# A change to a kernel

A Trainium2 kernel in raw Bass. Each change is traced through the code before it is run; then its result is given, and at the end why.

## The inputs

From the reference program:

~~~python
kernel_name = 'mk_dlrm_tower_d1_rec_r8_26dd7d'
~~~

The reference program's inputs, by name, type and shape:

~~~text
r_dense_features: float32 [512, 128]
ids: int32 [512, 26]
tbl_0: float32 [1250, 128]
tbl_1: float32 [1250, 128]
tbl_2: float32 [12500, 128]
tbl_3: float32 [1000, 128]
tbl_4: float32 [1000, 128]
tbl_5: float32 [1250, 128]
tbl_6: float32 [125000, 128]
tbl_7: float32 [1250, 128]
tbl_8: float32 [1000, 128]
tbl_9: float32 [1250, 128]
tbl_10: float32 [1000, 128]
tbl_11: float32 [1000, 128]
tbl_12: float32 [1250, 128]
tbl_13: float32 [12500, 128]
tbl_14: float32 [1000, 128]
tbl_15: float32 [1250, 128]
tbl_16: float32 [12500, 128]
tbl_17: float32 [1000, 128]
tbl_18: float32 [12500, 128]
tbl_19: float32 [1000, 128]
tbl_20: float32 [1000, 128]
tbl_21: float32 [12500, 128]
tbl_22: float32 [12500, 128]
tbl_23: float32 [12500, 128]
tbl_24: float32 [1000, 128]
tbl_25: float32 [1000, 128]
W_top1: float32 [607, 512]
b_top1: float32 [512]
W_top2: float32 [512, 256]
b_top2: float32 [256]
W_top3: float32 [256, 1]
~~~

## The kernel

This version passes the check below.

~~~python
from contextlib import ExitStack
import numpy as np
import concourse.bass as bass
from concourse import mybir
ALU = mybir.AluOpType
ACT = mybir.ActivationFunctionType
F32 = mybir.dt.float32
F32R = mybir.dt.float32r
BF16 = mybir.dt.bfloat16
I32 = mybir.dt.int32
P = 128
B = 512
D = 128
F = 26
N = F + 1
NPAD = 32
TILES = B // P
BANK = 512
H1, H2 = 512, 256
M1, M2 = H1 // P, H2 // P
ONEHOT_TABLES = [4, 10, 11, 19, 20, 24, 25, 3, 8, 14]
LOOKUP_FROM = [0] * 8 + [P, 2 * P]
V = 1000
CH = 8
CH_V = CH - 1
VP = V // CH
VP_A = VP // 16 * 16
NOH = len(ONEHOT_TABLES)
WHOLE = LOOKUP_FROM.count(0)
TABLE_RING = 4
WORK_RING = 2
ROWS_RING = 3
def is_gathered(f, t):
    return f not in ONEHOT_TABLES or t * P < LOOKUP_FROM[ONEHOT_TABLES.index(f)]
GATHERED = [f for f in range(F) if is_gathered(f, 0)]
SOURCES = [[f + 1 for f in GATHERED if is_gathered(f, t)] for t in range(TILES)]
GROUPS = [(t, s[i:i + 4]) for t, s in enumerate(SOURCES) for i in range(0, len(s), 4)]
AFTER_LOOKUP = [[]] + [[h - 1] for h in range(1, WHOLE)]
BEFORE_QUARTER = [7]
BEFORE_LOOP = [8, 9, 10]
AT_START = [[], [], [17]]
IN_MIDDLE = [[11], [14], []]
AT_END = [[12, 13], [15, 16], []]
ORDER = sum(AFTER_LOOKUP, []) + BEFORE_QUARTER + BEFORE_LOOP
for _t in range(TILES - 1):
    ORDER += AT_START[_t] + IN_MIDDLE[_t] + AT_END[_t]
assert ORDER == list(range(len(GROUPS)))
GROUPS_UP_TO = [sum(t <= tile for t, _ in GROUPS) for tile in range(TILES)]
WARM_UP = 14
HIGH, LOW = PARTS = range(2)
TRI = 3
TRIANGLE = []
_at = 0
for _i in range(0, N, TRI):
    TRIANGLE.append((_i, N - 1 - _i, _at))
    _at += TRI * (N - 1 - _i)
ZC = -(-_at // P)
ZUSED = _at
def runs(features):
    out = []
    for slot, n in enumerate(features):
        if out and out[-1][1] + out[-1][2] == n:
            out[-1][2] += 1
        else:
            out.append([slot, n, 1])
    return out
def weight_rows():
    first_row = [D + sum(N - 1 - a for a in range(i)) for i in range(N)]
    out = []
    for i, length, at in TRIANGLE:
        for u in range(TRI):
            row, z, left = first_row[i + u], at + u * length, N - 1 - (i + u)
            if out and out[-1][0] + out[-1][2] == row and out[-1][1] + out[-1][2] == z:
                out[-1][2] += left
            elif left > 0:
                out.append([row, z, left])
    cut = []
    for row, z, left in out:
        while left:
            k = min(left, P - z % P)
            cut.append((row, z, k))
            row, z, left = row + k, z + k, left - k
    return cut
def build(nc, dense_by_column, ids, ids_by_table, tables, w1, b1, w2, b2, w3, identity, table_rows, out):
    with ExitStack() as ctx:
        def sb(name, shape, dt):
            return ctx.enter_context(nc.sbuf_tensor(name, shape, dt))
        def sem(name):
            return ctx.enter_context(nc.semaphore(name))
        ident_sb = sb("ident_sb", [P, P], F32)
        row_id = sb("row_id", [P, CH], F32)
        minus_row_id = sb("minus_row_id", [P, 1], F32)
        distance = sb("distance", [VP, B], F32)
        ident = ident_sb[:, :]
        nothing = sb("nothing", [P, BANK], BF16)
        ids_sb = sb("ids_sb", [P, TILES, F], I32)
        dense_sb = sb("dense_sb", [D, B], F32)
        rows_sb = sb("rows_sb", [P, ROWS_RING, len(GATHERED), D], F32)
        xt = sb("xt", [P, B, NPAD], F32)
        table_sb = sb("table_sb", [VP, TABLE_RING, CH * D], F32)
        parts_sb = [sb(f"part{i}_sb", [VP, WORK_RING, CH * D], F32R) for i in PARTS]
        idrow = sb("idrow", [P, TABLE_RING, B], I32)
        onehot = sb("onehot", [VP, WORK_RING, CH, B], F32R)
        zz = sb("zz", [P, N + 1, NPAD], F32)
        z = sb("z", [P, ZC * P], F32)
        zt = sb("zt", [P, 2, ZC, P], F32)
        h1 = sb("h1", [P, 2, M1, P], F32)
        h2 = sb("h2", [P, 2, M2, P], F32)
        w1z = sb("w1z", [P, ZC, H1], F32)
        w1d = sb("w1d", [P, 3, H1], F32)
        w2_sb = sb("w2_sb", [P, M1, H2], F32)
        w3_sb = sb("w3_sb", [P, M2], F32)
        b1_sb = sb("b1_sb", [P, M1], F32)
        b2_sb = sb("b2_sb", [P, M2], F32)
        y_sb = sb("y_sb", [1, B], F32)
        def bank(name, banks=1):
            return ctx.enter_context(nc.psum_tensor(name, [P, banks, BANK], F32))
        ps_a = bank("ps_a", 2)
        ps_rows = bank("ps_rows", 2)
        ps_gram = bank("ps_gram", 2)
        ps_z = bank("ps_z")
        ps_h2 = bank("ps_h2")
        SPB = P // 4 // 2
        ids_landed = sem("ids_landed")
        ident_landed = sem("ident_landed")
        row_id_landed = sem("row_id_landed")
        dense_landed = sem("dense_landed")
        w1d_landed = sem("w1d_landed")
        w1z_landed = sem("w1z_landed")
        layers_landed = sem("layers_landed")
        idrow_landed = [sem(f"idrow_landed{i}") for i in range(TABLE_RING)]
        table_landed = [sem(f"table_landed{i}") for i in range(TABLE_RING)]
        group_landed = [sem(f"group_landed{g}") for g in range(len(GROUPS))]
        nothing_zeroed = sem("nothing_zeroed")
        w1z_zeroed = sem("w1z_zeroed")
        pads_zeroed = sem("pads_zeroed")
        w1d_summed = sem("w1d_summed")
        onehot_ready = sem("onehot_ready")
        last_onehot_ready = sem("last_onehot_ready")
        dense_copied = sem("dense_copied")
        row_id_negated = sem("row_id_negated")
        distance_ready = sem("distance_ready")
        part_ready = [sem(f"part{i}_ready") for i in PARTS]
        lookup_done = sem("lookup_done")
        lookup_copied = sem("lookup_copied")
        group_turned = sem("group_turned")
        group_copied = sem("group_copied")
        gram_done = sem("gram_done")
        blocks_turned = sem("blocks_turned")
        triangle_packed = sem("triangle_packed")
        z_turned = sem("z_turned")
        z_copied = sem("z_copied")
        h1_done = sem("h1_done")
        h1_low_ready = sem("h1_low_ready")
        h1_high_ready = sem("h1_high_ready")
        h2_done = sem("h2_done")
        h2_ready = sem("h2_ready")
        y_done = sem("y_done")
        y_copied = sem("y_copied")
        stored = sem("stored")
        def diagonal(i, length):
            flat, step = zz[:, :, :].rearrange("p m n -> p (m n)"), NPAD + 1
            first = i * step + 1
            return flat[:, first:first + TRI * step].rearrange("p (r l) -> p r l", r=TRI)[:, :, 0:length]
        W1Z = weight_rows()
        block = ctx.enter_context(nc.Block())
        @block.sync
        def _(sp):
            def load_table(h):
                s, f = h % TABLE_RING, ONEHOT_TABLES[h]
                if h >= TABLE_RING:
                    sp.wait_ge(lookup_done, h - TABLE_RING + 1)
                sp.dma_start(idrow[:, s, :], ids_by_table[f:f + 1, :].to_broadcast([P, B])).then_inc(idrow_landed[s], 16)
                rows = tables[f].rearrange("(p c) d -> p (c d)", c=CH)
                sp.dma_start(table_sb[0:VP_A, s, :], rows[0:VP_A, :]).then_inc(table_landed[s], 16)
                sp.dma_start(table_sb[VP_A:VP, s, :], rows[VP_A:VP, :]).then_inc(table_landed[s], 16)
            sp.dma_start(ids_sb[:, :, :], ids.rearrange("(t p) f -> p t f", p=P)).then_inc(ids_landed, 16)
            sp.dma_start(row_id[:, :], table_rows).then_inc(row_id_landed, 16)
            load_table(0)
            sp.dma_start(ident_sb[:, :], identity).then_inc(ident_landed, 16)
            sp.dma_start(dense_sb[:, :], dense_by_column).then_inc(dense_landed, 16)
            for h in range(1, TABLE_RING):
                load_table(h)
            sp.wait_ge(w1z_zeroed, 1)
            per_table = -(-len(W1Z) // (NOH - TABLE_RING))
            for h in range(TABLE_RING, NOH):
                load_table(h)
                if h == TABLE_RING:
                    sp.dma_start(w1d[:, 0, :], w1[0:D, :]).then_inc(w1d_landed, 16)
                    sp.dma_start(w1d[:, 1, :], w1[w1.shape[0] - D:, :]).then_inc(w1d_landed, 16)
                first = (h - TABLE_RING) * per_table
                for row, at, count in W1Z[first:first + per_table]:
                    sp.dma_start(w1z[at % P:at % P + count, at // P, :], w1[row:row + count, :]).then_inc(w1z_landed, 16)
            sp.dma_start(w2_sb[:, :, :], w2.rearrange("(m p) n -> p m n", p=P)).then_inc(layers_landed, 16)
            with nc.allow_non_contiguous_dma(reason="biases and the last layer's weights: a value per partition"):
                sp.dma_start(w3_sb[:, :], w3.rearrange("(m p) o -> p (m o)", p=P)).then_inc(layers_landed, 16)
                sp.dma_start(b1_sb[:, :], b1.rearrange("(m p) -> p m", p=P)).then_inc(layers_landed, 16)
                sp.dma_start(b2_sb[:, :], b2.rearrange("(m p) -> p m", p=P)).then_inc(layers_landed, 16)
            sp.wait_ge(y_copied, TILES)
            sp.dma_start(out.rearrange("b o -> o b"), y_sb[:, :]).then_inc(stored, 16)
            sp.wait_ge(stored, 16)
        @block.gpsimd
        def _(pool):
            pool.wait_ge(ids_landed, 16)
            for g, (t, features) in enumerate(GROUPS):
                if t >= ROWS_RING and t != GROUPS[g - 1][0]:
                    pool.wait_ge(group_turned, GROUPS_UP_TO[t - ROWS_RING])
                for n in features:
                    f = n - 1
                    pool.indirect_dma_start(
                        rows_sb[:, t % ROWS_RING, GATHERED.index(f), :], None, tables[f],
                        bass.IndirectOffsetOnAxis(ids_sb[:, t, f:f + 1], 0),
                    ).then_inc(group_landed[g], 16)
        @block.tensor
        def _(pe):
            def lookup(h, parts=PARTS):
                w, lo = h % WORK_RING, LOOKUP_FROM[h]
                if HIGH in parts and h >= 2:
                    pe.wait_ge(lookup_copied, h - 1)
                for part in parts:
                    pe.wait_ge(part_ready[part], h + 1)
                    for c in range(CH):
                        if part == HIGH and c < CH_V:
                            pe.wait_ge(onehot_ready, CH_V * h + c + 1)
                        elif part == HIGH:
                            pe.wait_ge(last_onehot_ready, h + 1)
                        last = pe.matmul(ps_a[:, h % 2, lo:], parts_sb[part][:, w, c * D:(c + 1) * D],
                                         onehot[:, w, c, lo:], start=(part == HIGH and c == 0),
                                         stop=(part == LOW and c == CH - 1))
                if LOW in parts:
                    last.then_inc(lookup_done, 1)
            def turn_group(g):
                t, features = GROUPS[g]
                if g >= 2:
                    pe.wait_ge(group_copied, g - 1)
                if g == 0:
                    pe.wait_ge(ident_landed, 16)
                pe.wait_ge(group_landed[g], 16 * len(features))
                for slot, n in enumerate(features):
                    last = pe.transpose(ps_rows[:, g % 2, slot * P:(slot + 1) * P],
                                        rows_sb[:, t % ROWS_RING, GATHERED.index(n - 1), :], ident)
                last.then_inc(group_turned, 1)
            def gram(t, quarter):
                if quarter == 0:
                    pe.wait_ge(group_copied, GROUPS_UP_TO[t])
                    if t == 0:
                        pe.wait_ge(dense_copied, 1)
                    pe.wait_ge(lookup_copied, sum(lo < (t + 1) * P for lo in LOOKUP_FROM))
                    pe.wait_ge(pads_zeroed, t + 1)
                    if t:
                        pe.wait_ge(blocks_turned, t)
                for b in range(quarter * 8, quarter * 8 + 8):
                    k, s = b // SPB, b % SPB
                    for j in range(4):
                        x = xt[:, t * P + 32 * j + b, :]
                        last = pe.matmul(ps_gram[32 * j:32 * j + 32, k, s * N:(s + 1) * N], x, x[:, 0:N],
                                         start=True, stop=True)
                if quarter == 3:
                    last.then_inc(gram_done, 1)
            def turn_z(t):
                pe.wait_ge(triangle_packed, t + 1 if t < TILES - 1 else t + 2)
                if t:
                    pe.wait_ge(z_copied, t)
                for c in range(ZC):
                    last = pe.transpose(ps_z[:, 0, c * P:(c + 1) * P], z[:, c * P:(c + 1) * P], ident)
                last.then_inc(z_turned, 1)
            def layer1_dense(t):
                if t == 0:
                    pe.wait_ge(w1d_summed, 1)
                    pe.wait_ge(lookup_copied, NOH)
                else:
                    pe.wait_ge(h1_low_ready, t)
                    pe.wait_ge(h1_high_ready, t)
                for m in range(M1):
                    pe.matmul(ps_a[:, m // 2, (m % 2) * P:(m % 2 + 1) * P], w1d[:, 2, m * P:(m + 1) * P],
                              dense_sb[:, t * P:(t + 1) * P], start=(m % 2 == 0), stop=False, skip_group_check=True)
            def layer1_pairs(t, k):
                if k == 0:
                    if t == 0:
                        pe.wait_ge(w1z_landed, 16 * len(W1Z))
                    pe.wait_ge(z_copied, t + 1)
                for m in range(2 * k, 2 * k + 2):
                    for c in range(ZC):
                        last = pe.matmul(ps_a[:, k, (m % 2) * P:(m % 2 + 1) * P], w1z[:, c, m * P:(m + 1) * P],
                                         zt[:, t % 2, c, :], start=False, stop=(c == ZC - 1), skip_group_check=True)
                last.then_inc(h1_done, 1)
            def layer2(t, half):
                if half == 0:
                    pe.wait_ge(layers_landed, 64)
                    if t:
                        pe.wait_ge(y_copied, t)
                pe.wait_ge(h1_high_ready if half else h1_low_ready, t + 1)
                for k in range(half * M1 // 2, (half + 1) * M1 // 2):
                    for m in range(M2):
                        last = pe.matmul(ps_h2[:, 0, m * P:(m + 1) * P], w2_sb[:, k, m * P:(m + 1) * P], h1[:, t % 2, k, :],
                                         start=(k == 0 and m == 0), stop=(k == M1 - 1), skip_group_check=True)
                if half:
                    last.then_inc(h2_done, 1)
            def layer3(t):
                pe.wait_ge(h2_ready, t + 1)
                for k in range(M2):
                    last = pe.matmul(ps_h2[0:1, 0, H2:H2 + P], w3_sb[:, k:k + 1], h2[:, t % 2, k, :],
                                     start=(k == 0), stop=(k == M2 - 1))
                last.then_inc(y_done, 1)
            pe.wait_ge(nothing_zeroed, 1)
            for _ in range(WARM_UP):
                pe.matmul(ps_z[:, 0, :], nothing[:, 0:P], nothing[:, :], start=True, stop=True)
            for h in range(WHOLE):
                lookup(h)
                for g in AFTER_LOOKUP[h]:
                    turn_group(g)
            fill = [(h, part) for h in range(WHOLE, NOH) for part in PARTS]
            for quarter in range(4):
                if quarter == 3:
                    for g in BEFORE_QUARTER:
                        turn_group(g)
                gram(0, quarter)
                if fill:
                    h, part = fill.pop(0)
                    lookup(h, [part])
            assert not fill
            for g in BEFORE_LOOP:
                turn_group(g)
            layer1_dense(0)
            turn_z(0)
            for t in range(TILES - 1):
                for g in AT_START[t]:
                    turn_group(g)
                gram(t + 1, 0)
                layer1_pairs(t, 0)
                gram(t + 1, 1)
                for g in IN_MIDDLE[t]:
                    turn_group(g)
                layer1_pairs(t, 1)
                gram(t + 1, 2)
                layer2(t, 0)
                if t < TILES - 2:
                    layer2(t, 1)
                    gram(t + 1, 3)
                else:
                    gram(t + 1, 3)
                    layer2(t, 1)
                if t < TILES - 2:
                    layer3(t)
                for g in AT_END[t]:
                    turn_group(g)
                layer1_dense(t + 1)
                turn_z(t + 1)
                if t == TILES - 2:
                    layer3(t)
            t = TILES - 1
            layer1_pairs(t, 0)
            layer1_pairs(t, 1)
            layer2(t, 0)
            layer2(t, 1)
            layer3(t)
        BY_VECTOR = [len(TRIANGLE)] * (TILES - 1) + [len(TRIANGLE) - 4]
        @block.vector
        def _(dve):
            def zero_pads(t):
                dve.memset(xt[:, t * P:(t + 1) * P, N:NPAD], 0.0).then_inc(pads_zeroed, 1)
            dve.memset(nothing[:, :], 0.0).then_inc(nothing_zeroed, 1)
            dve.memset(w1z[:, :, :], 0.0).then_inc(w1z_zeroed, 1)
            zero_pads(0)
            dve.wait_ge(row_id_landed, 16)
            def prepare_lookup(h):
                s, w = h % TABLE_RING, h % WORK_RING
                dve.wait_ge(idrow_landed[s], 16 * (h // TABLE_RING + 1))
                if h >= WORK_RING:
                    dve.wait_ge(lookup_done, h - WORK_RING + 1)
                for c in range(CH_V):
                    dve.tensor_scalar(onehot[:, w, c, LOOKUP_FROM[h]:], idrow[0:VP, s, LOOKUP_FROM[h]:],
                                      row_id[0:VP, c:c + 1], None, ALU.is_equal).then_inc(onehot_ready, 1)
                dve.wait_ge(part_ready[HIGH], h + 1)
                dve.tensor_tensor(parts_sb[LOW][:, w, :], table_sb[:, s, :], parts_sb[HIGH][:, w, :].bitcast(F32),
                                  ALU.subtract).then_inc(part_ready[LOW], 1)
            for h in range(NOH):
                prepare_lookup(h)
            dve.memset(z[:, ZUSED:], 0.0)
            dve.wait_ge(w1d_landed, 32)
            dve.tensor_tensor(w1d[:, 2, :], w1d[:, 0, :], w1d[:, 1, :], ALU.add).then_inc(w1d_summed, 1)
            for t in range(1, TILES):
                zero_pads(t)
            for t in range(TILES):
                dve.wait_ge(gram_done, t + 1)
                if t:
                    dve.wait_ge(triangle_packed, t)
                dve.transpose(zz[:, 0:N, :], ps_gram[:, :, 0:SPB * N].rearrange("p k (s m) -> p m k s", m=N)) \
                   .then_inc(blocks_turned, 1)
                dve.wait_ge(blocks_turned, t + 1)
                if t:
                    dve.wait_ge(z_turned, t)
                for i, length, at in TRIANGLE[:BY_VECTOR[t]]:
                    last = dve.tensor_copy(
                        z[:, at:at + TRI * length].rearrange("p (r l) -> p r l", r=TRI),
                        diagonal(i, length))
                last.then_inc(triangle_packed, 1)
                dve.wait_ge(h1_done, 2 * (t + 1))
                if t == 0:
                    dve.wait_ge(layers_landed, 64)
                if t >= 2:
                    dve.wait_ge(h2_done, t - 1)
                for m in range(M1 // 2, M1):
                    last = dve.tensor_scalar(h1[:, t % 2, m, :], ps_a[:, 1, (m % 2) * P:(m % 2 + 1) * P],
                                             b1_sb[:, m:m + 1], 0.0, ALU.add, ALU.max)
                last.then_inc(h1_high_ready, 1)
        @block.scalar
        def _(act):
            def round_table(h):
                s, w = h % TABLE_RING, h % WORK_RING
                act.wait_ge(table_landed[s], 32 * (h // TABLE_RING + 1))
                if h >= WORK_RING:
                    act.wait_ge(lookup_done, h - WORK_RING + 1)
                act.copy(parts_sb[HIGH][:, w, :], table_sb[:, s, :]).then_inc(part_ready[HIGH], 1)
            def last_onehot(h):
                s, w, lo = h % TABLE_RING, h % WORK_RING, LOOKUP_FROM[h]
                act.wait_ge(idrow_landed[s], 16 * (h // TABLE_RING + 1))
                if h == 0:
                    act.wait_ge(row_id_negated, 1)
                else:
                    act.wait_ge(last_onehot_ready, h)
                act.activation(distance[:, lo:], idrow[0:VP, s, lo:], ACT.Abs, bias=minus_row_id[0:VP, :]) \
                   .then_inc(distance_ready, 1)
                if h >= WORK_RING:
                    act.wait_ge(lookup_done, h - WORK_RING + 1)
                act.wait_ge(distance_ready, h + 1)
                act.activation(onehot[:, w, CH - 1, lo:], distance[:, lo:], ACT.Relu, bias=1.0, scale=-1.0) \
                   .then_inc(last_onehot_ready, 1)
            def copy_lookup(h):
                act.wait_ge(lookup_done, h + 1)
                lo = LOOKUP_FROM[h]
                act.copy(xt[:, lo:, ONEHOT_TABLES[h] + 1], ps_a[:, h % 2, lo:]).then_inc(lookup_copied, 1)
            def copy_group(g):
                t, features = GROUPS[g]
                act.wait_ge(group_turned, g + 1)
                for slot, n, count in runs(features):
                    last = act.copy(
                        xt[:, t * P:(t + 1) * P, n:n + count],
                        ps_rows[:, g % 2, slot * P:(slot + count) * P].rearrange("p (n b) -> p b n", n=count))
                last.then_inc(group_copied, 1)
            def pack_triangle(t):
                act.wait_ge(blocks_turned, t + 1)
                if t:
                    act.wait_ge(z_turned, t)
                for i, length, at in TRIANGLE[BY_VECTOR[t]:]:
                    last = act.copy(z[:, at:at + TRI * length].rearrange("p (r l) -> p r l", r=TRI),
                                    diagonal(i, length))
                last.then_inc(triangle_packed, 1)
            def copy_z(t):
                act.wait_ge(z_turned, t + 1)
                if t >= 2:
                    act.wait_ge(h1_done, 2 * (t - 1))
                act.copy(zt[:, t % 2, :, :], ps_z[:, 0, 0:ZC * P].rearrange("p (c b) -> p c b", c=ZC)).then_inc(z_copied, 1)
            def relu1_low(t):
                act.wait_ge(h1_done, 2 * t + 1)
                if t == 0:
                    act.wait_ge(layers_landed, 64)
                if t >= 2:
                    act.wait_ge(h2_done, t - 1)
                for m in range(M1 // 2):
                    last = act.activation(h1[:, t % 2, m, :], ps_a[:, 0, m * P:(m + 1) * P], ACT.Relu, bias=b1_sb[:, m:m + 1])
                last.then_inc(h1_low_ready, 1)
            def relu2(t):
                act.wait_ge(h2_done, t + 1)
                if t >= 2:
                    act.wait_ge(y_done, t - 1)
                for m in range(M2):
                    last = act.activation(h2[:, t % 2, m, :], ps_h2[:, 0, m * P:(m + 1) * P], ACT.Relu, bias=b2_sb[:, m:m + 1])
                last.then_inc(h2_ready, 1)
            def copy_y(t):
                act.wait_ge(y_done, t + 1)
                act.copy(y_sb[:, t * P:(t + 1) * P], ps_h2[0:1, 0, H2:H2 + P]).then_inc(y_copied, 1)
            act.wait_ge(row_id_landed, 16)
            act.mul(minus_row_id[:, :], row_id[:, CH - 1:CH], -1.0).then_inc(row_id_negated, 1)
            for h in range(WORK_RING):
                last_onehot(h)
                round_table(h)
            act.wait_ge(dense_landed, 16)
            act.copy(xt[:, :, 0], dense_sb[:, :]).then_inc(dense_copied, 1)
            for h in range(NOH):
                copy_lookup(h)
                if h + WORK_RING < NOH:
                    round_table(h + WORK_RING)
                    last_onehot(h + WORK_RING)
                for g in AFTER_LOOKUP[h] if h < WHOLE else []:
                    copy_group(g)
                if h == WHOLE:
                    for g in BEFORE_QUARTER:
                        copy_group(g)
            for g in BEFORE_LOOP:
                copy_group(g)
            copy_z(0)
            for t in range(TILES - 1):
                for g in AT_START[t]:
                    copy_group(g)
                relu1_low(t)
                for g in IN_MIDDLE[t]:
                    copy_group(g)
                relu2(t)
                if t < TILES - 2:
                    copy_y(t)
                for g in AT_END[t]:
                    copy_group(g)
                if BY_VECTOR[t + 1] < len(TRIANGLE):
                    pack_triangle(t + 1)
                copy_z(t + 1)
                if t == TILES - 2:
                    copy_y(t)
            t = TILES - 1
            relu1_low(t)
            relu2(t)
            copy_y(t)
_INPUTS = ["ids"] + [f"tbl_{f}" for f in range(F)] + ["W_top1", "b_top1", "W_top2", "b_top2", "W_top3"]
def kernel(**inputs):
    import concourse.bacc as bacc
    from concourse.bass_utils import run_bass_kernel_spmd
    nc = bacc.Bacc("TRN2", target_bir_lowering=False, num_devices=1)
    arrays = {name: np.ascontiguousarray(inputs[name]) for name in _INPUTS}
    arrays["dense_by_column"] = np.ascontiguousarray(np.asarray(inputs["r_dense_features"]).T)
    arrays["ids_by_table"] = np.ascontiguousarray(np.asarray(inputs["ids"]).T)
    arrays["identity"] = np.eye(P, dtype=np.float32)
    arrays["table_rows"] = np.arange(P * CH, dtype=np.float32).reshape(P, CH)
    a = {name: nc.dram_tensor(name, x.shape, mybir.dt.from_np(x.dtype), kind="ExternalInput").ap()
         for name, x in arrays.items()}
    out = nc.dram_tensor("y", (B, 1), F32, kind="ExternalOutput").ap()
    build(nc, a["dense_by_column"], a["ids"], a["ids_by_table"], [a[f"tbl_{f}"] for f in range(F)],
          a["W_top1"], a["b_top1"], a["W_top2"], a["b_top2"], a["W_top3"], a["identity"], a["table_rows"], out)
    result = run_bass_kernel_spmd(nc, [arrays], core_ids=[0])
    return result.results[0]["y"]
~~~

## The check

Each version is built for the chip and then run in the instruction-level simulator with its race detector on. The run must end, and the outputs must be finite and agree with the reference within bounds. A version can fail by a data race, a semaphore race, a deadlock, NaN or inf, wrong values, a read of memory that it has not written, or a refusal by the build. The simulator fills memory that was never written with NaN and refuses most reads of bytes that still belong to an earlier tile.

## Change 1, to the kernel above

~~~diff
--- before.py
+++ after.py
@@ -147,6 +147,7 @@
         group_copied = sem("group_copied")
         gram_done = sem("gram_done")
         blocks_turned = sem("blocks_turned")
+        first_chunk_packed = sem("first_chunk_packed")
         triangle_packed = sem("triangle_packed")
         z_turned = sem("z_turned")
         z_copied = sem("z_copied")
@@ -162,6 +163,10 @@
             flat, step = zz[:, :, :].rearrange("p m n -> p (m n)"), NPAD + 1
             first = i * step + 1
             return flat[:, first:first + TRI * step].rearrange("p (r l) -> p r l", r=TRI)[:, :, 0:length]
+        def z_bank(t, c):
+            return ps_rows[:, 0, :] if t == TILES - 1 and c == 0 else ps_z[:, 0, :]
+        def h2_block(t, m):
+            return ps_rows[:, 1, 0:P] if t == TILES - 1 and m == M2 - 1 else ps_h2[:, 0, m * P:(m + 1) * P]
         W1Z = weight_rows()
         block = ctx.enter_context(nc.Block())
         @block.sync
@@ -257,12 +262,17 @@
                                          start=True, stop=True)
                 if quarter == 3:
                     last.then_inc(gram_done, 1)
-            def turn_z(t):
-                pe.wait_ge(triangle_packed, t + 1 if t < TILES - 1 else t + 2)
+            def turn_z(t, chunks):
+                if t < TILES - 1:
+                    pe.wait_ge(triangle_packed, t + 1)
+                elif 0 in chunks:
+                    pe.wait_ge(first_chunk_packed, 1)
+                else:
+                    pe.wait_ge(triangle_packed, t + 2)
                 if t:
                     pe.wait_ge(z_copied, t)
-                for c in range(ZC):
-                    last = pe.transpose(ps_z[:, 0, c * P:(c + 1) * P], z[:, c * P:(c + 1) * P], ident)
+                for c in chunks:
+                    last = pe.transpose(z_bank(t, c)[:, c * P:(c + 1) * P], z[:, c * P:(c + 1) * P], ident)
                 last.then_inc(z_turned, 1)
             def layer1_dense(t):
                 if t == 0:
@@ -274,16 +284,17 @@
                 for m in range(M1):
                     pe.matmul(ps_a[:, m // 2, (m % 2) * P:(m % 2 + 1) * P], w1d[:, 2, m * P:(m + 1) * P],
                               dense_sb[:, t * P:(t + 1) * P], start=(m % 2 == 0), stop=False, skip_group_check=True)
-            def layer1_pairs(t, k):
+            def layer1_pairs(t, k, chunks=range(ZC)):
                 if k == 0:
                     if t == 0:
                         pe.wait_ge(w1z_landed, 16 * len(W1Z))
-                    pe.wait_ge(z_copied, t + 1)
+                    pe.wait_ge(z_copied, t + 1 + (t == TILES - 1 and ZC - 1 in chunks))
                 for m in range(2 * k, 2 * k + 2):
-                    for c in range(ZC):
+                    for c in chunks:
                         last = pe.matmul(ps_a[:, k, (m % 2) * P:(m % 2 + 1) * P], w1z[:, c, m * P:(m + 1) * P],
                                          zt[:, t % 2, c, :], start=False, stop=(c == ZC - 1), skip_group_check=True)
-                last.then_inc(h1_done, 1)
+                if ZC - 1 in chunks:
+                    last.then_inc(h1_done, 1)
             def layer2(t, half):
                 if half == 0:
                     pe.wait_ge(layers_landed, 64)
@@ -296,9 +307,24 @@
                                          start=(k == 0 and m == 0), stop=(k == M1 - 1), skip_group_check=True)
                 if half:
                     last.then_inc(h2_done, 1)
+            def layer2_last():
+                t = TILES - 1
+                pe.wait_ge(y_copied, t)
+                for m in range(M2):
+                    for k in range(M1):
+                        if m == 0 and k == 0:
+                            pe.wait_ge(h1_low_ready, t + 1)
+                        if m == 0 and k == M1 // 2:
+                            pe.wait_ge(h1_high_ready, t + 1)
+                        last = pe.matmul(h2_block(t, m), w2_sb[:, k, m * P:(m + 1) * P], h1[:, t % 2, k, :],
+                                         start=(k == 0), stop=(k == M1 - 1))
+                    last.then_inc(h2_done, 1)
             def layer3(t):
-                pe.wait_ge(h2_ready, t + 1)
                 for k in range(M2):
+                    if t == TILES - 1:
+                        pe.wait_ge(h2_ready, M2 * t + k + 1)
+                    elif k == 0:
+                        pe.wait_ge(h2_ready, M2 * (t + 1))
                     last = pe.matmul(ps_h2[0:1, 0, H2:H2 + P], w3_sb[:, k:k + 1], h2[:, t % 2, k, :],
                                      start=(k == 0), stop=(k == M2 - 1))
                 last.then_inc(y_done, 1)
@@ -322,37 +348,44 @@
             for g in BEFORE_LOOP:
                 turn_group(g)
             layer1_dense(0)
-            turn_z(0)
+            turn_z(0, range(ZC))
             for t in range(TILES - 1):
                 for g in AT_START[t]:
                     turn_group(g)
-                gram(t + 1, 0)
-                layer1_pairs(t, 0)
-                gram(t + 1, 1)
-                for g in IN_MIDDLE[t]:
-                    turn_group(g)
-                layer1_pairs(t, 1)
-                gram(t + 1, 2)
-                layer2(t, 0)
                 if t < TILES - 2:
+                    gram(t + 1, 0)
+                    layer1_pairs(t, 0)
+                    gram(t + 1, 1)
+                    for g in IN_MIDDLE[t]:
+                        turn_group(g)
+                    layer1_pairs(t, 1)
+                    gram(t + 1, 2)
+                    layer2(t, 0)
                     layer2(t, 1)
                     gram(t + 1, 3)
+                    layer3(t)
+                    for g in AT_END[t]:
+                        turn_group(g)
+                    layer1_dense(t + 1)
+                    turn_z(t + 1, range(ZC))
                 else:
+                    layer1_pairs(t, 0)
+                    gram(t + 1, 0)
+                    gram(t + 1, 1)
+                    layer1_pairs(t, 1)
+                    gram(t + 1, 2)
                     gram(t + 1, 3)
+                    layer2(t, 0)
                     layer2(t, 1)
-                if t < TILES - 2:
-                    layer3(t)
-                for g in AT_END[t]:
-                    turn_group(g)
-                layer1_dense(t + 1)
-                turn_z(t + 1)
-                if t == TILES - 2:
+                    layer1_dense(t + 1)
+                    turn_z(t + 1, range(1))
+                    turn_z(t + 1, range(1, ZC))
                     layer3(t)
             t = TILES - 1
-            layer1_pairs(t, 0)
-            layer1_pairs(t, 1)
-            layer2(t, 0)
-            layer2(t, 1)
+            for chunks in (range(1), range(1, ZC)):
+                layer1_pairs(t, 0, chunks)
+                layer1_pairs(t, 1, chunks)
+            layer2_last()
             layer3(t)
         BY_VECTOR = [len(TRIANGLE)] * (TILES - 1) + [len(TRIANGLE) - 4]
         @block.vector
@@ -394,6 +427,8 @@
                     last = dve.tensor_copy(
                         z[:, at:at + TRI * length].rearrange("p (r l) -> p r l", r=TRI),
                         diagonal(i, length))
+                    if t == TILES - 1 and at < P <= at + TRI * length:
+                        last.then_inc(first_chunk_packed, 1)
                 last.then_inc(triangle_packed, 1)
                 dve.wait_ge(h1_done, 2 * (t + 1))
                 if t == 0:
@@ -446,11 +481,14 @@
                     last = act.copy(z[:, at:at + TRI * length].rearrange("p (r l) -> p r l", r=TRI),
                                     diagonal(i, length))
                 last.then_inc(triangle_packed, 1)
-            def copy_z(t):
-                act.wait_ge(z_turned, t + 1)
+            def copy_z(t, chunks=range(ZC)):
+                first, count = chunks[0], len(chunks)
+                act.wait_ge(z_turned, t + 1 + (first > 0))
                 if t >= 2:
                     act.wait_ge(h1_done, 2 * (t - 1))
-                act.copy(zt[:, t % 2, :, :], ps_z[:, 0, 0:ZC * P].rearrange("p (c b) -> p c b", c=ZC)).then_inc(z_copied, 1)
+                act.copy(zt[:, t % 2, first:first + count, :],
+                         z_bank(t, first)[:, first * P:(first + count) * P].rearrange("p (c b) -> p c b", c=count)) \
+                   .then_inc(z_copied, 1)
             def relu1_low(t):
                 act.wait_ge(h1_done, 2 * t + 1)
                 if t == 0:
@@ -461,12 +499,12 @@
                     last = act.activation(h1[:, t % 2, m, :], ps_a[:, 0, m * P:(m + 1) * P], ACT.Relu, bias=b1_sb[:, m:m + 1])
                 last.then_inc(h1_low_ready, 1)
             def relu2(t):
-                act.wait_ge(h2_done, t + 1)
                 if t >= 2:
                     act.wait_ge(y_done, t - 1)
                 for m in range(M2):
-                    last = act.activation(h2[:, t % 2, m, :], ps_h2[:, 0, m * P:(m + 1) * P], ACT.Relu, bias=b2_sb[:, m:m + 1])
-                last.then_inc(h2_ready, 1)
+                    act.wait_ge(h2_done, t + 1 + (m if t == TILES - 1 else 0))
+                    act.activation(h2[:, t % 2, m, :], h2_block(t, m), ACT.Relu, bias=b2_sb[:, m:m + 1]) \
+                       .then_inc(h2_ready, 1)
             def copy_y(t):
                 act.wait_ge(y_done, t + 1)
                 act.copy(y_sb[:, t * P:(t + 1) * P], ps_h2[0:1, 0, H2:H2 + P]).then_inc(y_copied, 1)
@@ -503,7 +541,11 @@
                     copy_group(g)
                 if BY_VECTOR[t + 1] < len(TRIANGLE):
                     pack_triangle(t + 1)
-                copy_z(t + 1)
+                if t < TILES - 2:
+                    copy_z(t + 1)
+                else:
+                    copy_z(t + 1, range(1))
+                    copy_z(t + 1, range(1, ZC))
                 if t == TILES - 2:
                     copy_y(t)
             t = TILES - 1
~~~

### Trace

1. Hunks in order.
- New semaphore `first_chunk_packed`.
- Helpers `z_bank` (ps_rows bank 0 for t=3, chunk 0, else ps_z) and `h2_block` (ps_rows bank 1 for t=3, m=1, else ps_h2).
- `turn_z` takes chunks, and z_turned rises twice at t=3.
- `layer1_pairs` takes chunks. Its z_copied wait grows, and h1_done is raised only with chunk 2.
- `layer2_last` is new and raises h2_done twice. `layer3` waits on h2_ready counted in twos.
- The PE loop is rewritten for t=2 and for the tail.
- DVE gains an increment inside the triangle loop.
- ACT: `copy_z` by chunks, `relu2` waiting and incrementing per m, and two `copy_z` calls at t=2.

2. Constants. TRIANGLE offsets and ends are 0-78, 78-147, 147-207, 207-258, 258-300, 300-333, 333-357, 357-372, 372-378. There are nine entries, so ZC=3 and BY_VECTOR[3]=5. GATHERED has 18 tables, and the sources per tile are 18, 17, 16, 16. That gives 5+5+4+4 = 18 groups, numbered 0..17.

3. `if t == TILES - 1 and at < P <= at + TRI * length`: only entry 1 qualifies (78 < 128 <= 147). One increment results, on a different instruction from the one carrying `triangle_packed` (entry 4). Does it cover entry 0 as well? The Trainium skill's PSUM page gives the VectorE queue as strict FIFO, and the increment is attached to an engine instruction, so it fires on that copy's completion, behind entry 0's. Chunk 0 reads z[0:128]. The later DVE copies write from 147 and ACT writes from 300, so no bytes overlap.

4. Is z free for tile 3's packing? DVE waits `z_turned, t` = 3 and ACT waits the same value. Increments 1..3 come from turn_z(0..2). Increment 4 needs first_chunk_packed, which follows DVE's own wait. ACT may see 4 instead of 3, but the increments all come from PE in order, so >=3 still implies turn_z(2) is done. The `triangle_packed` wait is 5 = four DVE increments plus one ACT increment, the full total.

5. turn_z(3, range(1)) writes ps_rows bank 0, columns 0:128. Who last read that bank? Group 16 used bank 0 and group 17 used bank 1. gram(3,0) executed `pe.wait_ge(group_copied, GROUPS_UP_TO[t])` = 18 earlier on PE, so both ACT reads are finished. The ident operand and the F32 dtypes are those used by the other transposes into ps_rows.

6. turn_z(3, range(1,3)) writes ps_z[128:384]. copy_z(2) read ps_z, and `z_copied, t` = 3 covers it. Meanwhile ACT may read ps_rows bank 0 for chunk 0, which is another bank. z_turned reaches 5.

7. ACT copy_z(3, range(1)): z_turned >= 4, and h1_done >= 4 so layer1_pairs(1) no longer reads zt slot 1. Shapes are [P,1,P] on both sides. copy_z(3, range(1,3)): first=1, z_turned >= 5, ps_z[:,128:384] as c=2, destination zt[:,1,1:3,:]. z_copied goes 4, then 5. PE reading zt chunk 0 during the second copy touches other bytes.

8. layer1_pairs(3, 0, range(1)) waits z_copied >= 4. With range(1,3) the wait is 3+1+1 = 5. The k=1 calls follow on the same PE queue. For t=0..2 the wait stays t+1.

Accumulation: layer1_dense(3) starts each ps_a bank with one start, then the order is chunk 0 for banks 0 and 1, then chunks 1 and 2 for each. No other start touches those banks, so has_written stays set. h1_done rises at the chunk-2 calls to 7 and 8. relu1_low(3) waits 7, after which PE writes only ps_a bank 1. DVE waits 8 for bank 1.

9. Removed code in the t=2 iteration: IN_MIDDLE[2] and AT_END[2] are empty, so no group is lost. Group 17 is still turned from AT_START[2].

Moved code: layer1_pairs(2,0) now precedes gram(3,0). It needs z_copied 3, given at the end of ACT's t=1 iteration. ACT first needs nothing of t=2 for that, so there is no cycle. The grams still wait blocks_turned 3 before writing ps_gram.

10. Deadlock walk from t=2.
- PE: pairs(2,0) gives h1_done 5, then gram 0 and 1, pairs(2,1) gives 6, gram 2 and 3 give gram_done 4. layer2(2,0) needs y_copied 2, given in iteration 1, and h1_low_ready 3. layer2(2,1) needs h1_high_ready 3, which DVE gives before it waits for gram_done 4. h2_done becomes 3.
- PE: layer1_dense(3) has its ready counts of 3. turn_z chunk 0 needs DVE entry 1, which needs blocks_turned 4 and z_turned 3: available.
- ACT: copy_group(17), relu1_low(2), relu2(2) (h2_done 3), pack_triangle(3), which gives triangle_packed 5 with DVE. PE then does turn_z chunks 1 and 2.
- ACT copies both parts and waits y_done 3 in copy_y(2). PE layer3(2) supplies it after h2_ready 6. No cycle appears.

11. h2_ready: relu2 raises it M2=2 times per tile, so after t=0,1,2 it is 2,4,6. layer3 waits 2(t+1) for t<3. For t=3 it waits 3*2+0+1 = 7 at k=0 and 8 at k=1. These match relu2(3), m=0 and m=1.
h2_done: 1,2,3, then layer2_last gives 4 and 5. relu2(3) waits 4+0 and 4+1. The older waits `h2_done, t - 1` reach at most 2 and still name layer2(0) and layer2(1).

12. layer2_last: `y_copied` 3 frees ps_h2, whose last reader was copy_y(2). At m=0, k=0 waits h1_low_ready 4 and k=2 waits h1_high_ready 4; m=1 follows in PE order. layers_landed was already waited for on PE. Start at k=0 clears only its own bank: ps_h2 for m=0 and ps_rows bank 1 for m=1. The second has held nothing live since group 17 was copied.

13. Bank overlap at the tail. ACT relu of m=0 reads ps_h2 while PE writes m=1 into ps_rows bank 1. ACT relu of m=1 reads ps_rows bank 1 while layer3 k=0 writes ps_h2, and that matmul waits h2_ready 7, so the ps_h2 read has ended. layer3's start clears bits in ps_h2, where block m=0 has already been consumed. Between layer3's k=0 and k=1 no other start touches ps_h2. copy_y(3) waits y_done 4. No same-bank pair remains unordered.

14. WAR on h1 and h2: h1 slot 1 is overwritten after h2_done >= 2, h2 slot 1 after y_done >= 2, which still precedes the first activation in relu2. For t<2 the slots are fresh.

15. Legality: the new matmul outputs are F32 PSUM, [P,128], each in one bank. The F32 activation reads PSUM and writes SBUF. `z_bank(...)[...]` slices a view again, as `x[:, 0:N]` does. No SBUF grows, and there is one more semaphore.

16. Weighing: no fault was found. The riskiest new access is the reuse of ps_rows banks 0 and 1 for tile 3. It is closed by `pe.wait_ge(group_copied, GROUPS_UP_TO[t])` in gram(3,0). Next is the early chunk-0 transpose, closed by the increment on entry 1. The expectation is that the version passes.

Verdict before the run: it passes the check (chance of passing: 93 in 100).

### Result

The version passed the check.

## Why change 1 passed

A near version failed with a data race:

~~~text
PsumBankConflict: PSUM bank conflict (core 0): PE WRITE(ps_h2) and the earlier Activation READ(ps_h2) both use PSUM bank 7, partitions 0-31, and nothing orders them: the earlier instruction is Activation instruction #68 and engine PE is only synchronized with Activation instructions through #67.
Prior Instruction I-1740 : ACT Activation wait:S[h2_done]>=1 out=[dt.float32@h2_set+128:[[512, 128], [1, 128]]] in=[dt.float32@ps_h2_set+128:[[512, 128], [1, 128]], dt.float32@b2_sb_set+1:[[2, 128], [1, 1]], 1, 0] func=ActivationFunctionType.Relu  update:S[h2_ready]++1
[cut]
~~~

From that version to this one:

~~~diff
--- before.py
+++ after.py
@@ -322,5 +322,8 @@
             def layer3(t):
                 for k in range(M2):
-                    pe.wait_ge(h2_ready, M2 * t + k + 1)
+                    if t == TILES - 1:
+                        pe.wait_ge(h2_ready, M2 * t + k + 1)
+                    elif k == 0:
+                        pe.wait_ge(h2_ready, M2 * (t + 1))
                     last = pe.matmul(ps_h2[0:1, 0, H2:H2 + P], w3_sb[:, k:k + 1], h2[:, t % 2, k, :],
                                      start=(k == 0), stop=(k == M2 - 1))
~~~

The easiest place to break is `layer3`. For tiles 0 to 2, `h2_block` keeps both layer-2 blocks in `ps_h2`, which `layer3` also writes at `ps_h2[0:1, 0, H2:H2 + P]`. `relu2` now raises `h2_ready` after each block, so tile t's first increment leaves the block 1 read of that bank unfinished. `pe.wait_ge(h2_ready, M2 * (t + 1))` at `k == 0` demands both: 2, 4, 6.

The near version waited `M2 * t + k + 1`, which is 1 for tile 0 at k=0. Its message names PE WRITE(ps_h2) against Activation #68, I-1740, which reads `ps_h2_set+128` (block 1) after `h2_done]>=1`. PE was synchronized only through #67, likely the block 0 activation. The pair is therefore likely `layer3(0)` at k=0. Write columns 256 to 383 and read columns 128 to 255 are disjoint, but the bank and partitions 0-31 are shared.

The early wait survives only for tile 3. There block 1 lies in `ps_rows[:, 1, 0:P]`, so a wait for 7 leaves ACT reading another bank.

The rule comes from the message (same bank and partitions, nothing orders them). The Trainium skill's PSUM page agrees: two engines must not access one bank × quadrant together, even at different columns. The chip was not run.

The trace in hindsight. The forecast was right. Steps 11 and 13 decided it, but only in part. Step 11 counted the wait `2(t+1)` for t<3 without saying that it keeps PE off the bank ACT reads for block 1. Step 13 argued the bank overlap for the tail alone, and step 16 named the `ps_rows` reuse as the riskiest access, not this one. Step 3 inferred from strict FIFO that entry 0's copy completes before entry 1's; the page states queue order, not that completion. The pass shows no deadlock, race or bank conflict in the simulator for the chunked z path; it settles nothing about the chip.

To carry over. When a semaphore raised once per tile is split into one increment per block, check that each consumer writing the same PSUM bank × quadrant still waits for the last block's read. With nothing else ordering the remaining block's read before another engine's write, an early wait is safe only where that block sits in another bank or another quadrant.
